# A change to a kernel

A Trainium2 kernel in raw Bass. Each change is traced through the code before it is run; then its result is given, and at the end why.

## The inputs

From the reference program:

~~~python
kernel_name = 'mk_decoder_postln_d1_seqx_r4_4f60dd'
~~~

The reference program's inputs, by name, type and shape:

~~~text
x: float32 [4, 512, 256]
ctx_1024: float32 [4, 512, 256]
L0_attn_q_w: float32 [256, 256]
L0_attn_k_w: float32 [256, 256]
L0_attn_v_w: float32 [256, 256]
L0_attn_b_w: float32 [4, 256]
L0_attn_convq_w: float32 [256, 4]
L0_attn_convk_w: float32 [256, 4]
L0_attn_convv_w: float32 [256, 4]
L0_attn_fir_s: float32 [4, 64, 3]
L0_attn_fir_l: float32 [4, 64, 31]
L0_attn_fir_wd: float32 [4, 64, 64]
L0_attn_g1_w: float32 [512, 316]
L0_attn_g1_b: float32 [512]
L0_attn_g2_w: float32 [20, 512]
L0_attn_g2_b: float32 [20]
L0_attn_value_bias: float32 [4]
L0_attn_log_temp: float32 [4]
L0_attn_floor_logit: float32 [4]
L0_attn_onorm_w: float32 [64]
L0_attn_o_w: float32 [256, 256]
L0_xattn_Wq: float32 [256, 256]
L0_xattn_bq: float32 [256]
L0_xattn_Wk: float32 [256, 256]
L0_xattn_bk: float32 [256]
L0_xattn_Wv: float32 [256, 256]
L0_xattn_bv: float32 [256]
L0_xattn_Wo: float32 [256, 256]
L0_xattn_bo: float32 [256]
L0_ffn_w_gate: int32 [768, 256]
L0_ffn_w_up: int32 [768, 256]
L0_ffn_w_down: int32 [256, 768]
~~~

## The kernel

This version passes the check below. Parts that the changes do not touch are left out, as marked.

~~~python
from contextlib import ExitStack
import numpy as np
import concourse.bass as bass
from concourse import mybir
F32 = mybir.dt.float32
I32 = mybir.dt.int32
BF16 = mybir.dt.bfloat16
ALU = mybir.AluOpType
ACT = mybir.ActivationFunctionType
AX = mybir.AxisListType
P = 128
B, L, D = 4, 512, 256
H, DK = 4, 64
KT = D // P
TT = L // P
BT = B * TT
NJ = L // DK
CONV_K, FIR_S, FIR_L, FIR_W = 4, 3, 31, 64
LEVELS = 6
GH = 2 * D
NG = 5
HID = 768
MF = HID // P
XH, XD = 16, 16
TOPK = 6
PIECE = 8
NPIECE = D // PIECE
TOEP_BUFS = 4
# ... lines 29 to 35 stand in the diff
    c["ident"] = np.eye(P)
    row, col = i[:, None] % DK, i[None, :] % DK
    c["above"] = (row < col)
    c["mask_upper"] = (i[None, :] >= i[:, None])
    c["level0"] = -((row % 2 == 1) & (col == row - 1)).astype(float)
    c["ident2"] = (row == col)
# ... lines 42 to 47 left out
    heads = np.zeros((P, KT, COLS + 12))
    for m in range(KT):
        heads[i, m, 12 + 2 * m + i // DK] = 1.0
    c["heads"] = heads
# ... lines 52 to 74 left out
    def __init__(self, sem, per_round, base=0):
        self.sem, self.n, self.base = sem, per_round, base
    def at(self, rnd, k):
        return rnd * self.n + (self.base + k)
    def two_before(self, rnd):
        return rnd * self.n + (self.base - self.n)
def carve(arena, sizes, at=0):
    out = {}
    for name, shape in sizes.items():
        n = int(np.prod(shape))
        v = arena[:, at:at + n]
        if len(shape) == 2:
            v = v.rearrange("p (a b) -> p a b", a=shape[0])
        elif len(shape) == 3:
            v = v.rearrange("p (a b c) -> p a b c", a=shape[0], b=shape[1])
        elif len(shape) == 4:
            v = v.rearrange("p (a b c d) -> p a b c d", a=shape[0], b=shape[1], c=shape[2])
        out[name] = v
        at += n
    assert at <= arena.shape[1], (at, arena.shape)
    return out
def over_last(ap, n):
    return ap.unsqueeze(len(ap.shape)).broadcast_to(list(ap.shape) + [n])
def over_tiles(ap, n):
    return ap.unsqueeze(1).broadcast_to([ap.shape[0], n] + list(ap.shape[1:]))
def norm_statistics(dve, scratch, b, x, buf, sig, summed):
# ... lines 101 to 109 left out
    v.tensor_scalar(buf["ve"], buf["mv"][:, :, 1], 1e-5, None, ALU.add).then_inc(sig["ln_st"].sem, 1)
# ... lines 111 to 115 left out
def layer(nc, dr, out):
    ctx = ExitStack()
    with ctx:
        def sb(name, shape, dt=F32):
            return ctx.enter_context(nc.sbuf_tensor(name, shape, dt))
        def signals(stage, names, free, pair=False):
            return {n: Signal(nc.alloc_semaphore(name=f"{n}_{stage}"), k, (k * pair + 1) if n in free else 0)
# ... lines 123 to 125 left out
        banks = ctx.enter_context(nc.psum_tensor("bank", [P, 8, 512], F32))
        bank = [banks[:, i, :] for i in range(8)]
# ... lines 128 to 130 left out
        arena = sb("arena", [P, 30624])
# ... lines 132 to 134 left out
        ident = const["ident"]
# ... lines 136 to 141 left out
        qkv_w = sb("qkv_w", [P, KT, 3 * D])
# ... lines 143 to 153 left out
        conv_w = sb("conv_w", [P, 6, CONV_K])
# ... lines 155 to 165 left out
        g2_bias = sb("g2_bias", [P, NG * H])
        gate_par = sb("gate_par", [P, 3, H])
        inv_temp = sb("inv_temp", [P, H])
        inv_temp5 = sb("inv_temp5", [P, H, NG])
        floor = sb("floor", [P, H])
        keep = sb("keep", [P, H])
# ... lines 172 to 175 left out
        loaded = Signal(ctx.enter_context(nc.semaphore("loaded")), 0)
        ready = Signal(ctx.enter_context(nc.semaphore("ready")), 0)
        scratch = sb("scratch", [P, 1])[:]
        n_loads = [0]
        WL = B * NJ * D
        filtered = arena[:, 0:WL].rearrange("p (f t c) -> p f t c", f=2, c=D)
        SHORT, DELTA, PLAIN, WIDE, LONG = range(NG)
        TOEP = 2 * DK * PIECE
        toep = [arena[:, WL + i * TOEP:WL + (i + 1) * TOEP].rearrange("p (f c) -> p f c", c=PIECE) for i in range(TOEP_BUFS)]
        A2 = carve(arena, {
            "xT": (KT, L), "kq": (2, 4, L), "k_tok": (2, TT, D), "v_sc": (TT, D),
# ... lines 187 to 190 left out
            at=WL + TOEP_BUFS * TOEP)
        s2 = signals(2, {
            "xT_in": 16, "proj": 4, "tap_last": 4, "conv": 12, "silu": 4, "squares": 2, "beta_mm": 1, "beta_rows": 1, "beta_rows_out": 1, "ssq_mm": 1, "q_rows": 1, "q_rows_out": 1,
# ... lines 194 to 199 left out
        toep_in = [ctx.enter_context(nc.semaphore(f"toep_in{i}")) for i in range(TOEP_BUFS)]
        heads = const["heads"][:, :].rearrange("p (m c) -> p m c", m=KT)
        by_token = lambda x: x.rearrange("p (t c) -> p t c", t=TT)
        def load_keys_xT(sp, b):
            sp.dma_start(A2["xT"], dr["xT"][b].rearrange("(k p) t -> p k t", p=P)).then_inc(s2["xT_in"].sem, 16)
        def load_toep(sp, piece):
            i = piece % TOEP_BUFS
            for f in range(2):
# ... lines 208 to 215 stand in the diff
            "sums_out": 1, "pads": 0}, ())
        def tap_one(nc, acc, src, m, j):
# ... lines 218 to 224 stand in the diff
                def load_xT(b):
                    sp.dma_start(A1[b % 2]["xT"], dr["xT"][b].rearrange("(k p) t -> p k t", p=P))\
                        .then_inc(s1[f"xT_in{b % 2}"].sem, 16)
                def load(dst, src):
                    sp.dma_start(dst, src).then_inc(loaded.sem, 16)
                    n_loads[0] += 1
                load_xT(0)
                sp.dma_start(qkv_w[:], dr["qkv_wT"].rearrange("(k p) n -> p k n", p=P)).then_inc(first_loaded.sem, 16)
                sp.dma_start(conv_w[:], dr["conv_w"].rearrange("(m p) j -> p m j", p=P)).then_inc(first_loaded.sem, 16)
                sp.dma_start(short_w[:], dr["fir_s"].rearrange("(k p) j -> p k j", p=P)).then_inc(first_loaded.sem, 16)
                sp.dma_start(ident[:], dr["c_ident"]).then_inc(first_loaded.sem, 16)
                load_xT(1)
                for n in const:
                    if n != "ident":
                        load(const[n][:], dr["c_" + n])
                sp.wait_ge(s1["pads"].sem, PADS)
# ... lines 241 to 243 left out
                load(g2_w[:, :, 0:NG * H], dr["g2_wT"].rearrange("(k p) n -> p k n", p=P))
# ... lines 245 to 250 left out
                load(g2_bias[:], dr["g2_b"].partition_broadcast(P))
                load(gate_par[:, :, :].rearrange("p a h -> p (a h)"), dr["gate_par"].partition_broadcast(P))
                for b in range(2, B):
                    sp.wait_ge(s1["proj"].sem, s1["proj"].at(b - 2, 2))
                    load_xT(b)
                load_keys_xT(sp, 0)
                for n in range(TOEP_BUFS):
# ... lines 258 to 330 stand in the diff
                act.wait_ge(first_loaded.sem, 16 * 4)
                def taps_last(b):
                    for m in range(KT):
# ... lines 334 to 352 stand in the diff
                def v_out(b):
# ... lines 354 to 398 stand in the diff
                dve.wait_ge(first_loaded.sem, 16 * 4)
                dve.wait_ge(s1["pads"].sem, PADS)
                def conv(b):
                    for m in range(KT):
                        for j in range(1, CONV_K):
                            if j == 1:
# ... lines 405 to 418 stand in the diff
                                continue
# ... lines 420 to 444 stand in the diff
                g.memset(half_exp[:, 1, :], 0.5).then_inc(s1["pads"].sem, 1)
        A3 = []
        for u in range(2):
            a3 = carve(arena, {
                "xT": (KT, L), "statT": (L,),
                "hdnT": (GH // P, L), "lgr": (P,), "lg": (TT, H, NG), "mx": (TT, H), "w": (TT, H, NG),
                "sq_b": (1024,), "x": (TT, D), "pv": (TT, D), "ps": (TT, D), "pd": (TT, D), "onT": (KT, L), "ssh": (TT * H,),
# ... lines 452 to 461 left out
        def load_turned_rows(sp, b):
            sp.dma_start(A3[b % 2]["xT"], dr["xT"][b].rearrange("(k p) t -> p k t", p=P)).then_inc(s3[f"xT3_in{b % 2}"].sem, 16)
# ... lines 464 to 489 left out
        def branch(n, b):
            t = bass.ds(b * TT, TT)
            src = {SHORT: short[:, t, :], DELTA: delta[:, t, :], PLAIN: v_tiles[:, t, 1, :],
# ... lines 493 to 510 left out
        with nc.Block() as block:
# ... lines 512 to 533 left out
            def _(pe):
# ... lines 535 to 539 left out
                def project(b, m):
                    if m == 0:
                        pe.wait_ge(s2["xT_in"].sem, s2["xT_in"].at(b, 16))
                    if m >= 2:
                        pe.wait_ge(s2["conv"].sem, s2["conv"].at(b, 3 * (m - 1)))
                    elif b:
                        pe.wait_ge(s2["attn_out"].sem, s2["attn_out"].at(b - 1, 4))
                    for k in range(KT):
                        i = mm(proj_bank(m)[:], qkv_w[:, k, m * P:(m + 1) * P], A2["xT"][:, k, :],
                               start=(k == 0), stop=(k == KT - 1))
                    i.then_inc(s2["proj"].sem, 1)
                def beta(b):
                    pe.wait_ge(s2["conv"].sem, s2["conv"].at(b, 9))
# ... lines 553 to 584 left out
                    pe.wait_ge(s2["silu"].sem, s2["silu"].at(b, 2))
# ... lines 586 to 636 left out
                        pe.wait_ge(s2["silu"].sem, s2["silu"].at(b, 4))
# ... lines 638 to 765 left out
                def outputs(b, t):
# ... lines 767 to 777 left out
                    for h in range(H):
                        i = mm(bank[O_BANK][:, col + h * DK:col + (h + 1) * DK], A2["atT"][:, t, h % 2, h // 2, :],
                               A2["U"][:, h * DK:(h + 1) * DK], start=(t == 0 and h == 0), stop=(h == H - 1),
                               skip_group_check=True)
# ... lines 782 to 790 left out
                        pe.wait_ge(s2["conv"].sem, s2["conv"].at(b + 1, 12))
# ... lines 792 to 853 left out
            def _(act):
                a = nc.scalar.activation
                def square(j):
# ... lines 857 to 867 left out
                    a(squares_of(j), rows_of_job(j), ACT.Square).then_inc(s2["squared"].sem, 1)
                def tap_last(b, m):
                    act.wait_ge(s2["proj"].sem, s2["proj"].at(b, m + 1))
                    a(kq_of(b)[:, m, :], proj_bank(m)[:], ACT.Copy, scale=conv_w[:, m, CONV_K - 1:CONV_K])\
                        .then_inc(s2["tap_last"].sem, 1)
                def silu(b, m):
                    act.wait_ge(s2["conv"].sem, s2["conv"].at(b, 3 * m + 3))
                    a(kq_of(b)[:, m, :], kq_of(b)[:, m, :], ACT.Silu).then_inc(s2["silu"].sem, 1)
                def filter_out(n, first=False):
# ... lines 877 to 879 left out
                    nc.scalar.copy(A2["fir_s"], fir_bank(n)[:, 0:D].rearrange("p (g t) -> p g t", g=4)[:, :, ::-1])\
                        .then_inc(s2["windows_out"].sem, 1)
                def tokens_out(n):
                    act.wait_ge(s2["turn_mm"].sem, n + 1)
                    nc.scalar.copy(filtered[:, :, :, n * PIECE:(n + 1) * PIECE].rearrange("p f t c -> p f c t"),
                                   fir_bank(n)[:, D:2 * D].rearrange("p (f c t) -> p f c t", f=2, c=PIECE))\
                        .then_inc(s2["fir_out"].sem, 1)
                def beta_rows_out(b):
                    act.wait_ge(s2["beta_rows"].sem, s2["beta_rows"].at(b, 1))
                    nc.scalar.copy(A2["R"][:, 0:P], bank[KS_BANK][:, 0:P]).then_inc(s2["beta_rows_out"].sem, 1)
# ... lines 890 to 895 stand in the diff
                        nc.scalar.copy(tok_of(b)[:, 2 * i2:2 * i2 + 2, :],
                                       turn_bank(i2)[:].rearrange("p (t c) -> p t c", t=2)).then_inc(s2["k_out"].sem, 1)
                def q_squares(b):
                    for m in range(KT):
                        act.wait_ge(s2["silu"].sem, s2["silu"].at(b, m + 3))
                        a(A2["sq"][:, m, :], qT_of(b)[:, m, :], ACT.Square).then_inc(s2["squares"].sem, 1)
                def k_back_out(b, *parts):
                    for i2 in parts:
                        act.wait_ge(s2["k_back"].sem, s2["k_back"].at(b, i2 + 1))
                        nc.scalar.copy(kT_of(b)[:, :, i2 * D:(i2 + 1) * D], bank[i2][:].rearrange("p (k c) -> p k c", k=KT))\
                            .then_inc(s2["kT_out"].sem, 1)
                def cross_out(b, th):
# ... lines 908 to 910 left out
                    nc.scalar.copy(A2["cross"][0:DK, 2 * th:2 * th + 2, :, :, :].rearrange("p t e k c -> p t e (k c)"),
# ... lines 912 to 935 left out
                def u_out(b, t):
                    act.wait_ge(s2["u_mm"].sem, s2["u_mm"].at(b, t + 1))
                    nc.scalar.copy(A2["U"], bank[KS_BANK][:, D:2 * D]).then_inc(s2["u_out"].sem, 1)
# ... lines 939 to 973 left out
                silu(0, 0)
                tap_last(0, 2)
                filter_out(1)
                silu(0, 1)
                tap_last(0, 3)
                filter_out(2)
# ... lines 980 to 985 stand in the diff
                q_squares(0)
                filter_out(4)
                filter_out(5)
                k_back_out(0, 0, 1)
                filter_out(6)
# ... lines 991 to 998 left out
            def _(dve):
                v = nc.vector
                def conv(b, m):
                    for j in range(1, CONV_K):
                        if j == 1:
                            dve.wait_ge(s2["tap_last"].sem, s2["tap_last"].at(b, m + 1))
                        else:
                            dve.wait_ge(s2["conv"].sem, s2["conv"].at(b, 3 * m + j - 1))
                        tap_one(nc, kq_of(b)[:, m, :], proj_bank(m), m, j).then_inc(s2["conv"].sem, 1)
# ... lines 1008 to 1015 left out
                def k_factors(b):
# ... lines 1017 to 1019 left out
                    v.tensor_scalar(A2["ss"][:, 16:32], A2["th"], 0.5, 0.5, ALU.mult, ALU.add).then_inc(s2["beta_out"].sem, 1)
                    dve.wait_ge(s2["c_steps"].sem, s2["c_steps"].at(b, 2))
                    v.tensor_scalar(A2["ks"], A2["ks"], 1e-6, None, ALU.add).then_inc(s2["c_steps"].sem, 1)
# ... lines 1023 to 1030 left out
                def q_sums(b):
                    dve.wait_ge(s2["ssq_mm"].sem, s2["ssq_mm"].at(b, 1))
                    v.tensor_scalar(A2["ss"][:, 0:16].rearrange("p (t h) -> p t h", t=TT), by_token(turn_bank(0)[:, P:2 * P])[:, :, 0:H], 1e-6, None,
                                    ALU.add).then_inc(s2["ss_eps"].sem, 1)
# ... lines 1035 to 1039 left out
                def gram_masks(b, th):
# ... lines 1041 to 1052 left out
                    v.tensor_tensor(x, x, over_tiles(const["ident2"][:], 4), ALU.add).then_inc(s2["x_out"].sem, 1)
# ... lines 1054 to 1122 left out
                    v.tensor_tensor(A2["S"][:, (t + 1) % 2, :, :], bank[S_BANK][:, 0:D].rearrange("p (k c) -> p k c", k=KT),
                                    over_tiles(const["blocks"][:], KT), ALU.mult).then_inc(s2["s_out"].sem, 1)
# ... lines 1125 to 1300 left out
        with nc.Block() as block:
# ... lines 1302 to 1330 left out
            def _(pe):
# ... lines 1332 to 1391 left out
                def project(b):
                    pe.wait_ge(s3["oT_out"].sem, s3["oT_out"].at(b, 2))
                    pe.wait_ge(s3["st_out"].sem, s3["st_out"].at(min(b + 2, B - 1), 1))
                    for t in range(TT):
                        for k in range(KT):
                            i = mm(y_bank(t // 2)[:, (t % 2) * D:(t % 2 + 1) * D], A3[b % 2]["onT"][:, k, t * P:(t + 1) * P],
                                   ow_w[:, k, :], start=(k == 0), stop=(k == KT - 1))
                        if t % 2:
                            i.then_inc(s3["y_mm"].sem, 1)
# ... lines 1401 to 1560 left out
            def _(act):
# ... lines 1562 to 1590 left out
                def norm_out(b):
                    act.wait_ge(s3["nm_out"].sem, s3["nm_out"].at(b, 1))
                    for t in range(TT):
                        a(delta[:, b * TT + t, :], A3[b % 2]["xr"][:, t, :], ACT.Identity, bias=A3[b % 2]["nm"][:, t:t + 1],
                          scale=A3[b % 2]["rs"][:, t:t + 1]).then_inc(s3["x1_out"].sem, 1)
# ... lines 1596 to 1615 left out
                def v_out(b):
                    spectrum_out(b, "v", lambda i: KVF[b][:, 2 * i:2 * i + 2, D:2 * D])
                def evens_out(p):
                    act.wait_ge(s4["corr_mm"].sem, s4["corr_mm"].at(p, 1))
                    nc.scalar.copy(A4["Es"][rows_of(p), :], bank[CORR_BANK][rows_of(p), 0:HALF]).then_inc(s4["es_out"].sem, 1)
                def exps(p):
                    act.wait_ge(s4["top"].sem, s4["top"].at(p, 3))
                    r = rows_of(p)
                    a(A4["ex"][r, :], A4["co"][r, 0:L], ACT.Exp, bias=A4["nb"][r, :], scale=1.0 / XD).then_inc(s4["exps"].sem, 1)
                    a(A4["e6"][r, :], A4["m8"][r, 0:TOPK], ACT.Exp, bias=A4["nb"][r, :], scale=1.0 / XD,
                      accum_out=A4["s6"][r, :]).then_inc(s4["exps"].sem, 1)
                def output_out(b):
                    for m in range(KT):
                        act.wait_ge(s4["ot_mm"].sem, s4["ot_mm"].at(b, m + 1))
                        nc.scalar.copy(eb_of(b)[:, m, :], ot_bank(b, m)[:, 0:HALF]).then_inc(s4["eb_out"].sem, 1)
                def norm4_out(b):
                    act.wait_ge(s4["nm_out"].sem, s4["nm_out"].at(b, 1))
                    for t in range(TT):
                        a(short[:, b * TT + t, :], xr_of(b)[:, t, :], ACT.Identity, bias=A4["nm"][:, b, t:t + 1],
                          scale=A4["rs"][:, b, t:t + 1]).then_inc(s4["x2_out"].sem, 1)
                def ffn_weights():
                    act.wait_ge(ffn_in.sem, 16 * 3)
                    for w, src in ((wg, ffn[0]), (wu, ffn[1])):
                        nc.scalar.copy(w.rearrange("p k n -> p (k n)"), src.bitcast(I32)).then_inc(ffn_ready.sem, 1)
                    act.wait_ge(ffn_ready.sem, 1)
                    nc.scalar.copy(wd.rearrange("p k n -> p (k n)"), ffn[2].bitcast(I32)).then_inc(ffn_ready.sem, 1)
                roots()
                statistics_out(0)
                a(A3[0]["sq_b"].rearrange("p (t h c) -> p t h c", t=TT, h=H), branch(DELTA, B - 1), ACT.Square).then_inc(s3["last_sq"].sem, 1)
# ... lines 1645 to 1685 left out
                v_out(2)
# ... lines 1687 to 1690 left out
                v_out(3)
# ... lines 1692 to 1694 left out
                exps(1)
                ffn_weights()
                output_out(2)
                output_out(3)
                for b in range(B):
                    norm4_out(b)
# ... lines 1701 to 1706 stand in the diff
                    for x in early(1):
                        v.tensor_scalar(x, x, 1.0 / DK, 1e-8, ALU.mult, ALU.max).then_inc(s3["small"].sem, 1)
                def last_delta():
                    v.tensor_reduce(late_of(0), branch(DELTA, B - 1), AX.X, ALU.add).then_inc(s3["last_red"].sem, 1)
                    v.tensor_reduce(late_of(2), branch(DELTA, B - 1), AX.X, ALU.max,
                                    apply_absolute_value=True).then_inc(s3["last_red"].sem, 1)
                    dve.wait_ge(s3["last_sq"].sem, 1)
                    v.tensor_reduce(late_of(1), A3[0]["sq_b"].rearrange("p (t h c) -> p t h c", t=TT, h=H), AX.X, ALU.add)\
# ... lines 1715 to 1720 left out
                def softmax_before(b):
# ... lines 1722 to 1724 left out
                    v.tensor_tensor(flat(lg), by_token(bank[LG_BANK][:, P:2 * P])[:, :, 0:NG * H],
                                    over_tiles(g2_bias[:], TT), ALU.add).then_inc(s3["lg_pre"].sem, 1)
# ... lines 1727 to 1732 left out
                    v.tensor_tensor(groups(lg), groups(lg), over_last(mx, NG), ALU.subtract).then_inc(s3["lg_pre"].sem, 1)
                def softmax_after(b):
# ... lines 1735 to 1737 left out
                    v.tensor_reduce(mx, groups(lg), AX.X, ALU.add).then_inc(s3["lg_post"].sem, 1)
# ... lines 1739 to 1741 left out
                    v.tensor_tensor(A3[u]["mx"], A3[u]["mx"], over_tiles(keep[:], TT), ALU.mult).then_inc(s3["lg_post"].sem, 1)
                    dve.wait_ge(s3["lg_post"].sem, s3["lg_post"].at(b, 3))
                    v.tensor_tensor(groups(w), groups(lg), over_last(mx, NG), ALU.mult).then_inc(s3["lg_post"].sem, 1)
# ... lines 1745 to 1759 left out
                def weigh_rest(b):
# ... lines 1761 to 1767 left out
                    v.tensor_tensor(A3[u]["ps"], A3[u]["ps"], A3[u]["pd"], ALU.add).then_inc(s3["p_sd"].sem, 1)
                def head_sums(b):
                    u = b % 2
                    for i2 in range(2):
                        dve.wait_ge(s3["mix_sq"].sem, s3["mix_sq"].at(b, i2 + 1))
                        v.tensor_reduce(A3[u]["ssh"][:, i2 * 8:i2 * 8 + 8],
                                        A3[u]["sq_b"][:, i2 * 2 * D:(i2 + 1) * 2 * D].rearrange("p (g c) -> p g c", c=DK),
                                        AX.X, ALU.add).then_inc(s3["mix_ss"].sem, 1)
                        dve.wait_ge(s3["mix_ss"].sem, s3["mix_ss"].at(b, 2 * i2 + 1))
                        ss = A3[u]["ssh"][:, i2 * 8:i2 * 8 + 8]
                        v.tensor_scalar(ss, ss, 1.0 / DK, 1e-5, ALU.mult, ALU.add).then_inc(s3["mix_ss"].sem, 1)
                def head_norm(b):
                    u = b % 2
                    for i2 in range(2):
                        dve.wait_ge(s3["r_head"].sem, s3["r_head"].at(b, i2 + 1))
                        v.tensor_tensor(A3[u]["on"][:, 2 * i2:2 * i2 + 2, :].rearrange("p t (h c) -> p (t h) c", h=H),
                                        mix_bank(i2)[:].rearrange("p (g c) -> p g c", c=DK),
                                        over_last(A3[u]["rh"][:, i2 * 8:i2 * 8 + 8], DK), ALU.mult).then_inc(s3["o_norm"].sem, 1)
                def residual(b):
                    u = b % 2
                    dve.wait_ge(s3[f"x3_in{u}"].sem, s3[f"x3_in{u}"].at(b // 2, 16))
                    for i2 in range(2):
                        dve.wait_ge(s3["y_mm"].sem, s3["y_mm"].at(b, i2 + 1))
                        v.tensor_tensor(A3[u]["xr"][:, 2 * i2:2 * i2 + 2, :], A3[u]["x"][:, 2 * i2:2 * i2 + 2, :],
                                        y_bank(i2)[:].rearrange("p (t c) -> p t c", t=2), ALU.add).then_inc(s3["res"].sem, 1)
# ... lines 1793 to 1798 left out
                def sums(b):
# ... lines 1800 to 1839 left out
                def best(p):
# ... lines 1841 to 1844 left out
                    v.tensor_tensor(A4["co"][r, 0:HALF], es, od, ALU.add).then_inc(s4["co_out"].sem, 1)
                    v.tensor_tensor(A4["co"][r, HALF:L], es, od, ALU.subtract).then_inc(s4["co_out"].sem, 1)
                    dve.wait_ge(s4["co_out"].sem, s4["co_out"].at(p, 2))
                    v.memset(scratch, 0.0)
                    v.max(A4["m8"][r, :], A4["co"][r, 0:L]).then_inc(s4["top"].sem, 1)
# ... lines 1850 to 1864 left out
                    v.tensor_tensor(A4["aeo"][r, 0:HALF], lo, hi, ALU.add).then_inc(s4["a_steps"].sem, 1)
                    v.tensor_tensor(A4["aeo"][r, HALF:L], lo, hi, ALU.subtract).then_inc(s4["a_steps"].sem, 1)
# ... lines 1867 to 1871 left out
                def delays_out(p):
                    dve.wait_ge(s4["af_mm"].sem, s4["af_mm"].at(p, 1))
                    af = bank[TURN4_BANK][:, 4 * PW:4 * PW + 8 * XH].rearrange("p (e ri u h) -> p e ri u h", e=2, ri=2, u=2)
                    a1, a2, a3 = (af_of(p, n) for n in range(3))
                    mask = lambda x: x.unsqueeze(2).broadcast_to([P, 2, 2, XH])
                    v.tensor_copy(a1, af[:, :, 0, :, :]).then_inc(s4["af"].sem, 1)
# ... lines 1878 to 1883 left out
                    v.tensor_tensor(a3, t1, t2, ALU.add).then_inc(s4["af"].sem, 1)
                def weighted(b):
                    p, pr = b // 2, pr_of(b)
                    a1, a2, a3 = (over_last(af_of(p, n)[:, :, b % 2, :], XD) for n in range(3))
# ... lines 1888 to 1895 left out
                    v.tensor_tensor(hd(pr[:, 0]), hd(spectra(b, "vr")), a1, ALU.mult).then_inc(s4["of_prod"].sem, 1)
# ... lines 1897 to 1902 left out
                    v.tensor_tensor(of_of(b)[:, 1::2, :], pr[:, 2], pr[:, 3], ALU.add).then_inc(s4["of"].sem, 1)
                def output_sum(b):
                    for m in range(KT):
                        dve.wait_ge(s4["eb_out"].sem, s4["eb_out"].at(b, m + 1))
                        eb, od = eb_of(b)[:, m, :], ot_bank(b, m)[:, HALF:L]
                        v.tensor_tensor(ot_of(b)[:, m, 0:HALF], eb, od, ALU.add).then_inc(s4["ot_out"].sem, 1)
                        v.tensor_tensor(ot_of(b)[:, m, HALF:L], eb, od, ALU.subtract).then_inc(s4["ot_out"].sem, 1)
                def residual4(b):
# ... lines 1911 to 1913 left out
                    for i2 in range(2):
                        dve.wait_ge(s4["y4_mm"].sem, s4["y4_mm"].at(b, i2 + 1))
                        v.tensor_tensor(xr_of(b)[:, 2 * i2:2 * i2 + 2, :], x1_of(b)[:, 2 * i2:2 * i2 + 2, :],
                                        y4_bank(b, i2)[:].rearrange("p (t c) -> p t c", t=2), ALU.add)\
                            .then_inc(s4["res4"].sem, 1)
                def norms(b):
                    norm_statistics(dve, scratch, b, xr_of(b), ln_of(b), s4, "res4")
                def shift4(b):
# ... lines 1922 to 1927 stand in the diff
                softmax_after(0)
                weigh_first(0)
                weigh_rest(0)
                for b in range(B):
                    if b:
# ... lines 1933 to 1942 left out
                    head_sums(b)
# ... lines 1944 to 1987 left out
            def _(pool):
# ... lines 1989 to 2002 left out
                def ctx_sums(b):
# ... lines 2004 to 2007 left out
                    g.tensor_tensor(ceo[:, 0, :, :], c[:, 0:2, :], c[:, 2:4, :], ALU.add).then_inc(s4["ceo"].sem, 1)
                    g.tensor_tensor(ceo[:, 1, :, :], c[:, 0:2, :], c[:, 2:4, :], ALU.subtract).then_inc(s4["ceo"].sem, 1)
                def with_bias(b):
                    pool.wait_ge(s4["xeo"].sem, s4["xeo"].at(b, 2))
                    g.tensor_tensor(x1_of(b), x1_of(b), over_tiles(xo_b[:], TT), ALU.add).then_inc(s4["x1b_out"].sem, 1)
# ... lines 2013 to 2048 left out
        with nc.Block() as block:
# ... lines 2050 to 2057 left out
            def _(pe):
# ... lines 2059 to 2077 left out
                def down(b, m):
# ... lines 2079 to 2081 left out
                    for t in range(TT):
                        for j, part in enumerate(("h_lo", "h_mid", "h_hi")):
                            i = mm(bank[6 + t // 2][:, (t % 2) * D:(t % 2 + 1) * D], parts[b % 2][part][:, m, t * P:(t + 1) * P],
                                   wd[:, m, :], start=(m == 0 and j == 0 and t % 2 == 0), stop=(m == MF - 1 and j == 2),
                                   skip_group_check=True)
# ... lines 2087 to 2235 left out
~~~

## The check

Each version is built for the chip and then run in the instruction-level simulator with its race detector on. The run must end, and the outputs must be finite and agree with the reference within bounds. A version can fail by a data race, a semaphore race, a deadlock, NaN or inf, wrong values, a read of memory that it has not written, or a refusal by the build. The simulator fills memory that was never written with NaN and refuses most reads of bytes that still belong to an earlier tile.

## Change 1, to the kernel above

~~~diff
--- before.py
+++ after.py
@@ -29,7 +29,7 @@
 HALF = L // 2
 BIG = 3.0e38
 COLS = 32
-PADS = 8
+PADS = 12
 def shape_constants():
     i = np.arange(P)
     c = {}
@@ -208,8 +208,10 @@
                 src = dr[("toep_w", "toep_l")[f]][piece]
                 src = bass.AP(src.tensor, src.offset, [[PIECE, P], [1, DK * PIECE]])
                 sp.dma_start(toep[i][:, f * DK:(f + 1) * DK, :].rearrange("p f c -> p (f c)"), src).then_inc(toep_in[i], 16)
-        A1 = [carve(arena, {"xT": (KT, L), "acc": (KT, L), "vT": (KT, DK + L), "sh": (KT, L), "v_sq": (KT, L), "sh_sq": (KT, L),
-                            "rows": (P,)}, at=WL + TOEP_BUFS * TOEP + KT * L + u * 6500) for u in range(2)]
+        at1 = WL + TOEP_BUFS * TOEP + KT * L
+        A1 = [carve(arena, {"xT": (KT, L), "acc": (KT, L), "sh": (KT, L), "v_sq": (KT, L), "sh_sq": (KT, L), "rows": (P,)},
+                    at=at1 + u * 5248) for u in range(2)]
+        vT = [carve(arena, {"vT": (KT, DK + L)}, at=at1 + 2 * 5248 + b * KT * (DK + L))["vT"] for b in range(B)]
         s1 = signals(1, {
             "xT_in0": 16, "xT_in1": 16, "proj": 2, "tap_last": 2, "conv": 6, "silu": 2, "v_turned": 4, "sh_turned": 2,
             "v_out": 4, "sh_out": 2, "sh_conv": 6, "v_squared": 2, "sh_squared": 2, "sums": 1, "rows_out": 1, "rows_turned": 1,
@@ -218,7 +220,7 @@
             return nc.vector.scalar_tensor_tensor(out=acc[:, j:L], in0=src[:, 0:L - j],
                                                   scalar=conv_w[:, m, CONV_K - 1 - j:CONV_K - j], in1=acc[:, j:L],
                                                   op0=ALU.mult, op1=ALU.add)
-        pairs = [(2 * p, 2 * p + 1) for p in range(B // 2)]
+        v_bank, sums_bank = (lambda n: bank[n % 3]), bank[3]
         with nc.Block() as block:
             @block.sync
             def _(sp):
@@ -258,73 +260,83 @@
                     load_toep(sp, n)
             @block.tensor
             def _(pe):
-                pair_bank = lambda b, m: bank[2 * (b % 2) + m]
-                short_bank = lambda b, i2: bank[4 + 2 * (b % 2) + i2]
-                sums_bank = lambda b: bank[4 + 2 * (b % 2)]
-                def project(b):
-                    pe.wait_ge(s1[f"xT_in{b % 2}"].sem, s1[f"xT_in{b % 2}"].at(b // 2, 16))
-                    if b >= 2:
-                        pe.wait_ge(s1["conv"].sem, s1["conv"].at(b - 2, 6))
-                    for m in range(KT):
-                        for k in range(KT):
-                            i = nc.tensor.matmul(pair_bank(b, m)[:], qkv_w[:, k, (m + 4) * P:(m + 5) * P], A1[b % 2]["xT"][:, k, :],
-                                                 start=(k == 0), stop=(k == KT - 1))
-                        i.then_inc(s1["proj"].sem, 1)
+                turned_bank = lambda w: bank[4 + w % 2]
+                sums_at = lambda b: sums_bank[:, (b % 2) * D:(b % 2 + 1) * D]
+                def project(n):
+                    b, m = n // KT, n % KT
+                    if m == 0:
+                        pe.wait_ge(s1[f"xT_in{b % 2}"].sem, s1[f"xT_in{b % 2}"].at(b // 2, 16))
+                    if n >= 3:
+                        pe.wait_ge(s1["conv"].sem, 3 * (n - 2))
+                    for k in range(KT):
+                        i = nc.tensor.matmul(v_bank(n)[:], qkv_w[:, k, (m + 4) * P:(m + 5) * P], A1[b % 2]["xT"][:, k, :],
+                                             start=(k == 0), stop=(k == KT - 1))
+                    i.then_inc(s1["proj"].sem, 1)
                 def turn_v(b):
                     pe.wait_ge(s1["silu"].sem, s1["silu"].at(b, 2))
-                    if b >= 2:
-                        pe.wait_ge(s1["sums_out"].sem, s1["sums_out"].at(b - b % 2 - 1, 1))
                     for w in range(4):
-                        if b:
-                            pe.wait_ge(s1["v_out"].sem, s1["v_out"].at(b - 1, w + 1))
+                        if b or w >= 2:
+                            pe.wait_ge(s1["v_out"].sem, 4 * b + w - 1)
                         for j in range(2):
                             for k in range(KT):
                                 c = (2 * w + j) * DK
-                                i = nc.tensor.transpose(bank[4 + w][:, j * D + k * P:j * D + (k + 1) * P],
-                                                        A1[b % 2]["vT"][:, k, c:c + P], ident[:])
+                                i = nc.tensor.transpose(turned_bank(w)[:, j * D + k * P:j * D + (k + 1) * P],
+                                                        vT[b][:, k, c:c + P], ident[:])
                         i.then_inc(s1["v_turned"].sem, 1)
                 def turn_short(b):
                     pe.wait_ge(s1["sh_conv"].sem, s1["sh_conv"].at(b, 6))
-                    pe.wait_ge(s1["v_out"].sem, s1["v_out"].at(b - b % 2 + 1, 4))
                     for i2 in range(2):
+                        if b:
+                            pe.wait_ge(s1["sh_out"].sem, s1["sh_out"].at(b - 1, i2 + 1))
                         for t in range(2):
                             for k in range(KT):
-                                i = nc.tensor.transpose(short_bank(b, i2)[:, t * D + k * P:t * D + (k + 1) * P],
+                                i = nc.tensor.transpose(bank[6 + i2][:, t * D + k * P:t * D + (k + 1) * P],
                                                         A1[b % 2]["sh"][:, k, (2 * i2 + t) * P:(2 * i2 + t + 1) * P], ident[:])
                         i.then_inc(s1["sh_turned"].sem, 1)
                 def head_sums(b):
-                    pe.wait_ge(loaded.sem, 16 * n_loads[0])
+                    if b == 0:
+                        pe.wait_ge(loaded.sem, 16 * n_loads[0])
                     pe.wait_ge(s1["v_squared"].sem, s1["v_squared"].at(b, 2))
                     pe.wait_ge(s1["sh_squared"].sem, s1["sh_squared"].at(b, 2))
-                    pe.wait_ge(s1["sh_out"].sem, s1["sh_out"].at(b, 1))
+                    if b >= 2:
+                        pe.wait_ge(s1["rows_out"].sem, s1["rows_out"].at(b - 2, 1))
                     a1 = A1[b % 2]
-                    rows = (a1["sh"], a1["sh_sq"], a1["vT"][:, :, DK:], a1["v_sq"])
+                    rows = (a1["sh"], a1["sh_sq"], vT[b][:, :, DK:], a1["v_sq"])
                     for j in range(4):
                         for m in range(KT):
                             for t in range(TT):
-                                i = nc.tensor.matmul(sums_bank(b)[COLS * t:COLS * (t + 1), 0:P], heads[:, m, 12 - 4 * j:12 - 4 * j + COLS],
+                                i = nc.tensor.matmul(sums_at(b)[COLS * t:COLS * (t + 1), 0:P], heads[:, m, 12 - 4 * j:12 - 4 * j + COLS],
                                                      rows[j][:, m, t * P:(t + 1) * P], start=(j == 0 and m == 0),
-                                                     stop=(j == 3 and m == KT - 1))
+                                                     stop=(j == 3 and m == KT - 1), skip_group_check=True)
                     i.then_inc(s1["sums"].sem, 1)
                 def turn_sums(b):
                     pe.wait_ge(s1["rows_out"].sem, s1["rows_out"].at(b, 1))
-                    nc.tensor.transpose(sums_bank(b)[:, P:2 * P], A1[b % 2]["rows"], ident[:]).then_inc(s1["rows_turned"].sem, 1)
+                    if b >= 2:
+                        pe.wait_ge(s1["sums_out"].sem, s1["sums_out"].at(b - 2, 1))
+                    nc.tensor.transpose(sums_at(b)[:, P:2 * P], A1[b % 2]["rows"], ident[:]).then_inc(s1["rows_turned"].sem, 1)
                 pe.wait_ge(first_loaded.sem, 16 * 4)
                 pe.wait_ge(s1["pads"].sem, PADS)
-                project(0)
-                project(1)
-                for b0, b1 in pairs:
-                    turn_v(b0)
-                    turn_v(b1)
-                    if b1 + 2 < B:
-                        project(b0 + 2)
-                        project(b1 + 2)
-                    turn_short(b0)
-                    head_sums(b0)
-                    turn_short(b1)
-                    head_sums(b1)
-                    turn_sums(b0)
-                    turn_sums(b1)
+                for n in range(5):
+                    project(n)
+                turn_v(0)
+                project(5)
+                turn_v(1)
+                project(6)
+                turn_short(0)
+                head_sums(0)
+                turn_short(1)
+                project(7)
+                turn_sums(0)
+                head_sums(1)
+                turn_v(2)
+                turn_sums(1)
+                turn_v(3)
+                turn_short(2)
+                head_sums(2)
+                turn_sums(2)
+                turn_short(3)
+                head_sums(3)
+                turn_sums(3)
             @block.scalar
             def _(act):
                 a = nc.scalar.activation
@@ -334,19 +346,21 @@
                         act.wait_ge(s1["proj"].sem, s1["proj"].at(b, m + 1))
                         if b >= 2:
                             act.wait_ge(s1["silu"].sem, s1["silu"].at(b - 2, 2))
-                        a(A1[b % 2]["acc"][:, m, :], bank[2 * (b % 2) + m][:], ACT.Copy, scale=conv_w[:, m + 4, CONV_K - 1:CONV_K])\
+                        a(A1[b % 2]["acc"][:, m, :], v_bank(KT * b + m)[:], ACT.Copy, scale=conv_w[:, m + 4, CONV_K - 1:CONV_K])\
                             .then_inc(s1["tap_last"].sem, 1)
                 def silus(b):
+                    for m in range(KT):
+                        act.wait_ge(s1["conv"].sem, s1["conv"].at(b, 3 * m + 3))
+                        a(vT[b][:, m, DK:], A1[b % 2]["acc"][:, m, :], ACT.Silu).then_inc(s1["silu"].sem, 1)
+                def v_squares(b):
                     if b >= 2:
                         act.wait_ge(s1["sums"].sem, s1["sums"].at(b - 2, 1))
                     for m in range(KT):
-                        act.wait_ge(s1["conv"].sem, s1["conv"].at(b, 3 * m + 3))
-                        a(A1[b % 2]["vT"][:, m, DK:], A1[b % 2]["acc"][:, m, :], ACT.Silu).then_inc(s1["silu"].sem, 1)
-                def v_squares(b):
-                    for m in range(KT):
                         act.wait_ge(s1["silu"].sem, s1["silu"].at(b, m + 1))
-                        a(A1[b % 2]["v_sq"][:, m, :], A1[b % 2]["vT"][:, m, DK:], ACT.Square).then_inc(s1["v_squared"].sem, 1)
+                        a(A1[b % 2]["v_sq"][:, m, :], vT[b][:, m, DK:], ACT.Square).then_inc(s1["v_squared"].sem, 1)
                 def short_squares(b):
+                    if b >= 2:
+                        act.wait_ge(s1["sums"].sem, s1["sums"].at(b - 2, 1))
                     for m in range(KT):
                         act.wait_ge(s1["sh_conv"].sem, s1["sh_conv"].at(b, 3 * m + 3))
                         a(A1[b % 2]["sh_sq"][:, m, :], A1[b % 2]["sh"][:, m, :], ACT.Square).then_inc(s1["sh_squared"].sem, 1)
@@ -354,45 +368,54 @@
                     for w in range(4):
                         act.wait_ge(s1["v_turned"].sem, s1["v_turned"].at(b, w + 1))
                         nc.scalar.copy(v_win[:, b * NJ + 2 * w:b * NJ + 2 * w + 2, :],
-                                       bank[4 + w][:].rearrange("p (t c) -> p t c", t=2)).then_inc(s1["v_out"].sem, 1)
+                                       bank[4 + w % 2][:].rearrange("p (t c) -> p t c", t=2)).then_inc(s1["v_out"].sem, 1)
                 def short_out(b):
                     for i2 in range(2):
                         act.wait_ge(s1["sh_turned"].sem, s1["sh_turned"].at(b, i2 + 1))
                         nc.scalar.copy(short[:, b * TT + 2 * i2:b * TT + 2 * i2 + 2, :],
-                                       bank[4 + 2 * (b % 2) + i2][:].rearrange("p (t c) -> p t c", t=2)).then_inc(s1["sh_out"].sem, 1)
+                                       bank[6 + i2][:].rearrange("p (t c) -> p t c", t=2)).then_inc(s1["sh_out"].sem, 1)
                 def rows_out(b):
                     act.wait_ge(s1["sums"].sem, s1["sums"].at(b, 1))
-                    nc.scalar.copy(A1[b % 2]["rows"], bank[4 + 2 * (b % 2)][:, 0:P]).then_inc(s1["rows_out"].sem, 1)
+                    if b >= 2:
+                        act.wait_ge(s1["rows_turned"].sem, s1["rows_turned"].at(b - 2, 1))
+                    nc.scalar.copy(A1[b % 2]["rows"], sums_bank[:, (b % 2) * D:(b % 2) * D + P]).then_inc(s1["rows_out"].sem, 1)
                 def sums_out(b):
                     act.wait_ge(s1["rows_turned"].sem, s1["rows_turned"].at(b, 1))
                     nc.scalar.copy(stats[:, b * TT:(b + 1) * TT, SHORT:PLAIN + 1:2, 0:2, :].rearrange("p t n s h -> p t n (s h)"),
-                                   by_token(bank[4 + 2 * (b % 2)][:, P:2 * P])[:, :, 0:16].rearrange("p t (n c) -> p t n c", n=2))\
+                                   by_token(sums_bank[:, (b % 2) * D + P:(b % 2 + 1) * D])[:, :, 0:16].rearrange("p t (n c) -> p t n c", n=2))\
                         .then_inc(s1["sums_out"].sem, 1)
-                def gate_constants():
-                    act.wait_ge(loaded.sem, 16 * n_loads[0])
-                    a(inv_temp[:], gate_par[:, 1, :], ACT.Exp, scale=-1.0).then_inc(ready.sem, 1)
-                    a(floor[:], gate_par[:, 2, :], ACT.Tanh, scale=0.5).then_inc(ready.sem, 1)
                 taps_last(0)
                 taps_last(1)
-                for b0, b1 in pairs:
-                    silus(b0)
-                    v_out(b0)
-                    silus(b1)
-                    v_out(b1)
-                    if b1 + 2 < B:
-                        taps_last(b0 + 2)
-                        taps_last(b1 + 2)
-                        gate_constants()
-                    v_squares(b0)
-                    short_squares(b0)
-                    short_out(b0)
-                    v_squares(b1)
-                    short_squares(b1)
-                    short_out(b1)
-                    rows_out(b0)
-                    rows_out(b1)
-                    sums_out(b0)
-                    sums_out(b1)
+                silus(0)
+                v_out(0)
+                silus(1)
+                taps_last(2)
+                v_out(1)
+                v_squares(0)
+                short_squares(0)
+                short_out(0)
+                v_squares(1)
+                taps_last(3)
+                short_squares(1)
+                short_out(1)
+                rows_out(0)
+                silus(2)
+                sums_out(0)
+                rows_out(1)
+                v_out(2)
+                sums_out(1)
+                silus(3)
+                v_out(3)
+                v_squares(2)
+                v_squares(3)
+                short_squares(2)
+                short_out(2)
+                rows_out(2)
+                sums_out(2)
+                short_squares(3)
+                short_out(3)
+                rows_out(3)
+                sums_out(3)
             @block.vector
             def _(dve):
                 v = nc.vector
@@ -405,14 +428,14 @@
                                 dve.wait_ge(s1["tap_last"].sem, s1["tap_last"].at(b, m + 1))
                             else:
                                 dve.wait_ge(s1["conv"].sem, s1["conv"].at(b, 3 * m + j - 1))
-                            tap_one(nc, A1[b % 2]["acc"][:, m, :], bank[2 * (b % 2) + m], m + 4, j).then_inc(s1["conv"].sem, 1)
+                            tap_one(nc, A1[b % 2]["acc"][:, m, :], v_bank(KT * b + m), m + 4, j).then_inc(s1["conv"].sem, 1)
                 def short_conv(b):
                     dve.wait_ge(s1["silu"].sem, s1["silu"].at(b, 2))
                     if b >= 2:
                         dve.wait_ge(s1["sums"].sem, s1["sums"].at(b - 2, 1))
                     for k in range(KT):
                         for j in range(FIR_S):
-                            src = A1[b % 2]["vT"][:, k, DK - j:DK - j + L]
+                            src = vT[b][:, k, DK - j:DK - j + L]
                             w = short_w[:, k, FIR_S - 1 - j:FIR_S - j]
                             if j == 0:
                                 v.tensor_scalar(A1[b % 2]["sh"][:, k, :], src, w, None, ALU.mult).then_inc(s1["sh_conv"].sem, 1)
@@ -420,25 +443,17 @@
                             dve.wait_ge(s1["sh_conv"].sem, s1["sh_conv"].at(b, FIR_S * k + j))
                             v.scalar_tensor_tensor(out=A1[b % 2]["sh"][:, k, :], in0=src, scalar=w, in1=A1[b % 2]["sh"][:, k, :],
                                                    op0=ALU.mult, op1=ALU.add).then_inc(s1["sh_conv"].sem, 1)
-                for b0, b1 in pairs:
-                    conv(b0)
-                    conv(b1)
-                    short_conv(b0)
-                    short_conv(b1)
-                dve.wait_ge(loaded.sem, 16 * n_loads[0])
-                dve.wait_ge(ready.sem, 2)
-                v.tensor_copy(inv_temp5[:], over_last(inv_temp[:], NG)).then_inc(ready.sem, 1)
-                v.tensor_scalar(floor[:], floor[:], 0.5, 0.5, ALU.mult, ALU.add).then_inc(ready.sem, 1)
-                dve.wait_ge(ready.sem, 4)
-                v.tensor_scalar(keep[:], floor[:], -4.0, 1.0, ALU.mult, ALU.add).then_inc(ready.sem, 1)
-                g2b = g2_bias[:].rearrange("p (h g) -> p h g", g=NG)
-                v.tensor_tensor(g2b[:, :, NG - 1], g2b[:, :, NG - 1], gate_par[:, 0, :], ALU.add).then_inc(ready.sem, 1)
+                for b in (0, 2):
+                    conv(b)
+                    conv(b + 1)
+                    short_conv(b)
+                    short_conv(b + 1)
             @block.gpsimd
             def _(pool):
                 g = nc.gpsimd
-                for u in range(2):
-                    g.memset(A1[u]["vT"][:, 0, 0:DK], 0.0).then_inc(s1["pads"].sem, 1)
-                    g.memset(A1[u]["vT"][:, 1, 0:DK], 0.0).then_inc(s1["pads"].sem, 1)
+                for b in range(B):
+                    g.memset(vT[b][:, 0, 0:DK], 0.0).then_inc(s1["pads"].sem, 1)
+                    g.memset(vT[b][:, 1, 0:DK], 0.0).then_inc(s1["pads"].sem, 1)
                 g.memset(beta_w[:], 0.0).then_inc(s1["pads"].sem, 1)
                 g.memset(g2_w[:], 0.0).then_inc(s1["pads"].sem, 1)
                 g.memset(half_exp[:, 0, :], -0.5).then_inc(s1["pads"].sem, 1)
@@ -890,6 +905,10 @@
                 def beta_tanh(b):
                     act.wait_ge(s2["beta_mm"].sem, s2["beta_mm"].at(b, 1))
                     a(A2["th"].rearrange("p (t h) -> p t h", t=TT), by_token(bank[KS_BANK][:, P:2 * P])[:, :, 0:H], ACT.Tanh, scale=0.5).then_inc(s2["beta_th"].sem, 1)
+                def gate_constants():
+                    act.wait_ge(loaded.sem, 16 * n_loads[0])
+                    a(inv_temp[:], gate_par[:, 1, :], ACT.Exp, scale=-1.0).then_inc(ready.sem, 1)
+                    a(floor[:], gate_par[:, 2, :], ACT.Tanh, scale=0.5).then_inc(ready.sem, 1)
                 def k_tokens(b):
                     for i2 in range(2):
                         act.wait_ge(s2["k_turned"].sem, s2["k_turned"].at(b, i2 + 1))
@@ -980,6 +999,7 @@
                 beta_rows_out(0)
                 k_tokens(0)
                 beta_tanh(0)
+                gate_constants()
                 silu(0, 2)
                 filter_out(3)
                 silu(0, 3)
@@ -1701,6 +1721,15 @@
             @block.vector
             def _(dve):
                 v = nc.vector
+                def gate_factors():
+                    dve.wait_ge(loaded.sem, 16 * n_loads[0])
+                    dve.wait_ge(ready.sem, 2)
+                    v.tensor_copy(inv_temp5[:], over_last(inv_temp[:], NG)).then_inc(ready.sem, 1)
+                    v.tensor_scalar(floor[:], floor[:], 0.5, 0.5, ALU.mult, ALU.add).then_inc(ready.sem, 1)
+                    dve.wait_ge(ready.sem, 4)
+                    v.tensor_scalar(keep[:], floor[:], -4.0, 1.0, ALU.mult, ALU.add).then_inc(ready.sem, 1)
+                    g2b = g2_bias[:].rearrange("p (h g) -> p h g", g=NG)
+                    v.tensor_tensor(g2b[:, :, NG - 1], g2b[:, :, NG - 1], gate_par[:, 0, :], ALU.add).then_inc(ready.sem, 1)
                 def small():
                     for x in early(0):
                         v.tensor_scalar(x, x, 1.0 / DK, None, ALU.mult).then_inc(s3["small"].sem, 1)
@@ -1922,6 +1951,7 @@
                     dve.wait_ge(s4["ln_rs"].sem, s4["ln_rs"].at(b, 1))
                     v.scalar_tensor_tensor(out=A4["nm"][:, b, :], in0=ln_of(b)["mv"][:, :, 0], scalar=-1.0, in1=A4["rs"][:, b, :],
                                            op0=ALU.mult, op1=ALU.mult).then_inc(s4["nm_out"].sem, 1)
+                gate_factors()
                 small()
                 last_delta()
                 softmax_before(0)
~~~

### Trace

1. Hunks in order.
- `PADS` goes from 8 to 12 (semaphore `pads`).
- `A1` loses `vT` and gets stride 5248; four `vT[b]` of shape (2, 576) are carved after it.
- `v_bank(n)` = bank n%3, `sums_bank` = bank 3.
- PE: `project(n)` per (b, m); `turn_v` into banks 4/5; `turn_short` into banks 6/7; `head_sums` and `turn_sums` into halves of bank 3; new waits, new order.
- ACT: matching banks; the `sums` wait moves from `silus` to both squares; `rows_out` gains a wait; `gate_constants` leaves; new order.
- DVE: `v_bank`, `vT[b]`; the gate arithmetic leaves.
- Pool: eight pad memsets instead of four.
- `gate_constants` moves to stage 2 ACT, `gate_factors` to stage 3 DVE (`ready`, `loaded`).

2. Arena, in elements. WL = 4·8·256 = 8192, the Toeplitz buffers take 4096, KT·L = 1024, so at1 = 13312. One `A1` is 5·1024 + 128 = 5248, equal to the stride. `vT` starts at 23808 and ends at 23808 + 4·1152 = 28416, under 30624. The carving of `short`, `v_win` and `stats` is left out.

3. Pads. Eight `vT` memsets plus `beta_w`, `g2_w` and two `half_exp` make 12, matching `PADS`. Columns 0:64 of every `vT[b]` are written before PE and DVE pass `wait_ge(pads, PADS)`; columns 64: come from `silus(b)`, and `turn_v` and `short_conv` wait `silu.at(b, 2)`.

4. Projection banks. Does `project(n)` overwrite bank n%3 while n−3 is still read? DVE runs conv(0), conv(1), conv(2), conv(3) in ascending order, three increments per n. n=3 waits conv ≥ 3 (n=0 done), n=5 waits ≥ 9 (n=2), n=7 waits ≥ 15 (n=4, bank 1). The ACT read in `taps_last` precedes the conv through `tap_last`. The line `pe.wait_ge(s1["conv"].sem, 3 * (n - 2))` closes it.

5. Banks 4/5. Turn number 4b+w reuses the bank of turn 4b+w−2, whose copy brings `v_out` to 4b+w−1. b=0, w=2 waits ≥ 1; b=1, w=0 waits ≥ 3 (w=2 of b=0, bank 4); b=3, w=3 waits ≥ 14. Counts agree. Banks 6/7: `turn_short(b)` waits `sh_out.at(b - 1, i2 + 1)`, the copy out of the same bank.

6. SBUF reuse by parity. `acc` for b ≥ 2 waits `silu.at(b - 2, 2)`. `sh`, `v_sq` and `sh_sq` wait `sums.at(b - 2, 1)`; `turn_short(b - 2)` reads `sh` earlier on PE, and the Trainium skill, "TensorE: Matmul & The Clock Gate", states that matmuls start and end in program order, a transpose being a matmul. `rows` waits `rows_turned.at(b - 2, 1)`. The `sums` wait dropped from `silus` guarded `vT` reuse, and each b now owns its `vT`.

7. Can the new orders block each other?
- `taps_last(1)` needs proj ≥ 4, which needs conv ≥ 3, available after `taps_last(0)`.
- `v_out(0)` needs `turn_v(0)`, behind `project(4)` (conv ≥ 6, xT of b=2 after proj ≥ 2).
- `taps_last(2)` needs proj ≥ 6: `project(5)` needs conv ≥ 9 from conv(1).
- `taps_last(3)` needs proj ≥ 8: `project(7)` sits behind `turn_short(1)` (needs `short_out(0)`, earlier on ACT) and needs conv ≥ 15, from conv(2) after `short_conv(1)`, which needs silu ≥ 4.
- `turn_sums(0)` needs `rows_out(0)`; `rows_out(1)` needs sums ≥ 2 from `head_sums(1)`; `v_out(2)` follows `turn_v(2)`; `sums_out(1)` follows `turn_sums(1)`.
- The tail for b=2 and b=3 alternates the same way.
Every wait is met by work issued earlier; no cycle appears.

8. Bank 3, by address. Columns: sums of even b 0:128, their turn 128:256; odd b 256:384 and 384:512. `head_sums(2)` waits rows_out ≥ 1 before rewriting 0:128, and `turn_sums(2)` waits sums_out ≥ 1 before rewriting 128:256. A `start=True` of `head_sums(1)` clears the bits of the bank in its quadrant, but the group of b=0 is closed by then and only bits are cleared, so the data in 128:256 stays.

9. Bank 3, by bank. Both parities now share one bank; before the change they used banks 4 and 6. The Trainium skill, "PSUM — Partial Sum Buffer", states that a TensorE write and a ScalarE read on one bank × quadrant collide even on disjoint columns, and that colliding reads return wrong data. Each ACT read of bank 3 is set against the PE writes near it.
- `rows_out(0)`: after sums ≥ 1, and the next PE write, `turn_sums(0)`, waits rows_out ≥ 1. Ordered.
- `sums_out(0)` reads columns 128:256 on all 128 partitions, with the single wait `rows_turned.at(0, 1)` = 1. PE issues `turn_sums(0)` and next `head_sums(1)`: 32 matmuls into `sums_at(1)[COLS * t:COLS * (t + 1), 0:P]`, columns 256:384, all four quadrants. Its waits are v_squared ≥ 4 and sh_squared ≥ 4; the `rows_out` wait applies only for b ≥ 2. Both counts are reached by `v_squares(1)` and `short_squares(1)`, which stand before `rows_out(0)` on ACT, so they say nothing about `sums_out(0)`. In the other direction, ACT runs `rows_out(0)`, `silus(2)`, `sums_out(0)`; `silus(2)` waits conv ≥ 15 and ≥ 18, which depend on `taps_last(2)` and not on `head_sums(1)`. The first ACT wait on sums ≥ 2 is in `rows_out(1)`, after `sums_out(0)`. Both the read and the 32 writes come behind `turn_sums(0)`, the read by its wait and the writes by PE queue order, and nothing orders them.
- `turn_sums(1)` waits rows_out ≥ 2, from an instruction behind `sums_out(0)` in the ACT queue.
- `head_sums(2)` waits v_squared ≥ 6, issued after `sums_out(1)`; `head_sums(3)` waits sh_squared ≥ 8, issued after `sums_out(2)`.
Only the pair `sums_out(0)` and `head_sums(1)` lacks an edge, and it is a same-bank conflict.

10. Gate constants. `gate_constants` gives ready = 2 in stage 2; `gate_factors` waits ≥ 2, adds two, waits ≥ 4 before reading `floor`, ends at 6 as before. `gate_par` is covered by the `loaded` wait. The writes to `g2_bias` and `inv_temp5` now sit on the same engine shortly before `softmax_before(0)`, with `small()` and `last_delta()` between; the waits at the head of `softmax_before` are left out, so this stays unjudged and would come later in any case.

11. Legality. New operands are PE writes to PSUM, ACT and DVE reads of PSUM, and Pool memsets on SBUF; each matmul output lies inside one bank, and the sums start on partitions 0, 32, 64, 96.

12. Weighing. Space, counts, pads and the wait chains hold. The one fault on the printed lines is in stage 1: the ScalarE read of bank 3 in `sums_out(0)` has no order with the TensorE writes of `head_sums(1)` into the same bank and quadrants. The missing edge exists on every schedule, and the check counts a bank conflict as a data race. A pass remains possible if the detector compares only bytes for this pair, since the columns are disjoint. The forecast is a data race by PSUM bank conflict on bank 3.

Verdict before the run: it fails with a data race (chance of passing: 27 in 100).

### Result

The version failed with a data race.

~~~text
PsumBankConflict: PSUM bank conflict (core 0): Activation READ(bank) and the earlier PE WRITE(bank) both use PSUM bank 3, partitions 0-31, and nothing orders them: the earlier instruction is PE instruction #106 and engine Activation is only synchronized with PE instructions through #97.
Prior Instruction I-228 :  PE Matmult out=[dt.float32@bank_set+1792:[[4096, 32], [1, 128]]] in=[dt.float32@arena_set+22656:[[30624, 128], [1, 128]], dt.float32@c_heads_set+8:[[88, 128], [1, 32]]] start_tensor_calc=False stop_tensor_calc=False tile_size=(128, 32) tile_position=(0, 0) 
Current Instruction I-472 : ACT TensorCopy wait:S[rows_turned_1]>=1 out=[dt.float32@stats_set:[[960, 128], [60, 4], [24, 2], [1, 8]]] in=[dt.float32@bank_set+1664:[[4096, 128], [32, 4], [1, 16]]]  update:S[sums_out_1]++1
~~~

## Trying a fix

Step 9 found this fault. Write offset 1792 is column 256 of bank 3, in `head_sums(1)`; read offset 1664 is column 128, in `sums_out(0)`. PE #106 lies past #97. `head_sums(b)` must first wait for the read of b - 1.

~~~diff
--- before.py
+++ after.py
@@ -301,4 +301,6 @@
                     if b >= 2:
                         pe.wait_ge(s1["rows_out"].sem, s1["rows_out"].at(b - 2, 1))
+                    if b:
+                        pe.wait_ge(s1["sums_out"].sem, s1["sums_out"].at(b - 1, 1))
                     a1 = A1[b % 2]
                     rows = (a1["sh"], a1["sh_sq"], vT[b][:, :, DK:], a1["v_sq"])
~~~

The waits ask for `sums_out` counts 1, 2 and 3. Each producing `sums_out(b - 1)` stands on ACT behind work that PE releases before `head_sums(b)`, and `sums_out(b)` needs the later `turn_sums(b)`, so neither a deadlock nor a semaphore race should arise. No space changes. The remaining risk is the moved gate arithmetic: `softmax_before(0)` reads `g2_bias` soon after its write, and its first waits are left out. That leaves a pass likely. Chance of passing: 82 in 100.

The patched version passed the check.

The run confirms that `head_sums(1)` now follows the read in `sums_out(0)`, and the stage 3 gate code met no fault on this run. The patch cures the fault, though the patched version was not run on a chip. It gives up the overlap of that read with the 32 matmuls. For b = 2 and 3, the squares' counts and ACT order already gave the order. Another place was `sums_out(0)`, waiting for `sums` ≥ 2.

## Why change 1 failed

The rule comes from the message and from the Trainium skill, "PSUM — Partial Sum Buffer": two engines must be kept apart per bank × quadrant, even on disjoint columns. Before the change the two members of a pair used separate banks, and the `sums_out` wait in `turn_v` held back the next pair.

By that page, an overlap on a chip raises `PSUM_COLLISION` (status 1004) and mostly gives the reader wrong data; whether the two overlap in time there is not run.

The trace in hindsight. The forecast was right. Step 9 decided it: after step 8 had checked bank 3 by address, it checked by bank and named the pair that the message reports. The result settles the doubt in step 12: the detector judges this pair by bank and quadrant, not by bytes. Step 2 (carving of `short`, `v_win`, `stats`) and step 10 (waits at the head of `softmax_before`) met left-out lines and stayed unjudged; the patched version passed without touching either. The last three orderings in step 9 rest on ACT queue order.

To carry over. When a change packs two PSUM results into column halves of one bank, check every ScalarE or VectorE access of that bank against each TensorE write to the other half in the same quadrants. Waits chosen by address may leave such a pair unordered; each pair needs a chain of semaphore waits and queue order, which may already be there.
